# A change to a kernel

A Trainium2 kernel in raw Bass. Each change is traced through the code before it is run; then its result is given, and at the end why.

## The inputs

The reference program's inputs, by name, type and shape:

~~~text
dense_ctx: float32 [512, 16]
ids: int32 [512, 39]
tbl_0: float32 [1000, 16]
tbl_1: float32 [12500, 16]
tbl_2: float32 [1000, 16]
tbl_3: float32 [12500, 16]
tbl_4: float32 [12500, 16]
tbl_5: float32 [12500, 16]
tbl_6: float32 [125000, 16]
tbl_7: float32 [1250, 16]
tbl_8: float32 [125000, 16]
tbl_9: float32 [12500, 16]
tbl_10: float32 [1250, 16]
tbl_11: float32 [12500, 16]
tbl_12: float32 [125000, 16]
tbl_13: float32 [12500, 16]
tbl_14: float32 [1000, 16]
tbl_15: float32 [125000, 16]
tbl_16: float32 [125000, 16]
tbl_17: float32 [1000, 16]
tbl_18: float32 [1250, 16]
tbl_19: float32 [1250, 16]
tbl_20: float32 [125000, 16]
tbl_21: float32 [1000, 16]
tbl_22: float32 [125000, 16]
tbl_23: float32 [12500, 16]
tbl_24: float32 [125000, 16]
tbl_25: float32 [12500, 16]
tbl_26: float32 [1250, 16]
tbl_27: float32 [12500, 16]
tbl_28: float32 [12500, 16]
tbl_29: float32 [1000, 16]
tbl_30: float32 [1000, 16]
tbl_31: float32 [12500, 16]
tbl_32: float32 [125000, 16]
tbl_33: float32 [1000, 16]
tbl_34: float32 [1000, 16]
tbl_35: float32 [12500, 16]
tbl_36: float32 [1250, 16]
tbl_37: float32 [12500, 16]
tbl_38: float32 [125000, 16]
W_top1: float32 [272, 512]
b_top1: float32 [512]
W_top2: float32 [512, 256]
b_top2: float32 [256]
W_top3: float32 [256, 1]
L0_rec_W0: float32 [1521, 128]
L0_rec_W1: float32 [4992, 128]
~~~

## The kernel

This version passes the check below. Parts that the changes do not touch are left out, as marked.

~~~python
from contextlib import ExitStack
import concourse.bass as bass
from concourse import mybir
F32 = mybir.dt.float32
F32R = mybir.dt.float32r
BF16 = mybir.dt.bfloat16
F16 = mybir.dt.float16
I32 = mybir.dt.int32
ALU = mybir.AluOpType
ACT = mybir.ActivationFunctionType
P = 128
B, NF, D, O = 512, 39, 16, 128
CTX, H1, H2 = 16, 512, 256
TILE = 128
TILES = B // TILE
PAIRS = NF * (NF + 1) // 2
KT = -(-PAIRS // P)
REM = PAIRS - (KT - 1) * P
LEAP = 32
R = 3 * NF
COLS = 512
GROUPS = TILE * D // COLS
GB = COLS // D
BB = P // D
SUB = GB // BB
HALVES = 2
HB = BB // HALVES
HP = P // HALVES
MX = NF + 1
SELS = KT + 1
GS = TILES * GROUPS
M1, M2 = H1 // P, H2 // P
STEP = KT
BACK = STEP - 1
ROWS0 = 2 * NF
TURNED = R + BACK
EARLY = 32
CHUNKS = 4
NR = 9
NL = 2
NE = 2
CH = GS * CHUNKS
LOOK_P = 125
LOOK_T = 2
LOOK_S = 8
MID_S = 10
PARTS = 3
UNREAD = 8
def tiles_of(i):
    return (0,) if i == 0 else (2 * i - 1, 2 * i)
def right_index(c):
    return c // CHUNKS * (CHUNKS - 1) + max(c % CHUNKS - 1, 0)
def right_chunk(rc):
    return rc // (CHUNKS - 1) * CHUNKS + 1 + rc % (CHUNKS - 1)
def turns_first(q):
    return q % GROUPS == GROUPS - 1 and q < GS - 1
L2_SHARE = 6
def layer2_part(c):
    t, i = c // (GROUPS * CHUNKS) - 1, c % (GROUPS * CHUNKS) - (CHUNKS + 1)
    if t < 0 or t == TILES - 1 or i < 0:
        return None
    m0 = i * L2_SHARE
    return (t, m0, min(m0 + L2_SHARE, NF)) if m0 < NF else None
def mlp_tile(q):
    return q // GROUPS - 1 if q % GROUPS == GROUPS - 1 and q >= GROUPS else None
def turn_entries():
    tile = [[("tile", t, b) for b in range(4)] for t in range(TILES)]
    e = [[("e", q, 0)] for q in range(GS)]
    z = [[("z", q, j) for j in range(SUB)] for q in range(GS)]
    out = tile[0]
    for q in range(GS):
        out = out + (tile[q // GROUPS + 1] if turns_first(q) else []) + (z[q - 1] if q else []) + e[q]
    return out + z[GS - 1]
def field(m):
    return (m - BACK) % NF
def cin_tower(nc, A, out):
    ctx = ExitStack()
    with ctx:
        def sb(name, shape, dt=F32):
            return ctx.enter_context(nc.sbuf_tensor(name, shape, dt))
        def sem(name):
            return ctx.enter_context(nc.semaphore(name))
        def windows(ap, offset, *dims):
            return bass.AP(ap.tensor, ap.offset + offset, [ap.ap[0]] + [list(d) for d in dims])
# ... lines 85 to 87 left out
        looked = [look + mid, look]
        def in_banks(t):
            ends = [0, NL1, NL1 + NM][:len(looked) - t + 1]
            cuts = sorted(set(range(0, ends[-1], 4)) | set(ends))
            return [(n0 // 4, n0 % 4 * TILE, n0, n1) for n0, n1 in zip(cuts, cuts[1:])]
        def gathered(t, f0, f1):
            return sum(1 for f in range(f0, f1) if t >= LOOK_T or f not in looked[t])
        ident = sb("ident", [P, P])
# ... lines 96 to 105 left out
        wt1_ctx = sb("wt1_ctx", [CTX, H1])
        wt2 = sb("wt2", [P, M1, H2])
        wt3 = sb("wt3", [P, M2])
        b1 = sb("b1", [P, M1])
        b2 = sb("b2", [P, M2])
        ctx_t = sb("ctx_t", [CTX, B])
        ids = sb("ids", [P, TILES, NF], I32)
        emb = sb("emb", [P, NE, NF * D])
        ext = sb("ext", [P, D, TURNED])
        turned_room = [sb(f"turned{p}", [P, GROUPS, COLS]) for p in range(2)]
        turned = [there[0:TURNED, :, :] for there in turned_room]
        left = [sb(f"left{p}", [R, COLS]) for p in range(NL)]
        prod0 = [sb(f"prod0{p}", [ROWS0, COLS]) for p in range(2)]
        right_all = sb("right", [P, NR * 2, COLS])
        right = [right_all[:, 2 * p:2 * p + 2, :] for p in range(NR)]
        x1_sb = [sb(f"x1_sb{p}", [P, SUB, O]) for p in range(2)]
        diag = [sb(f"diag{p}", [P, SUB, HB, MX]) for p in range(2)]
        z_all = sb("z_sb", [P, 2, MX, TILE])
        z_sb = [z_all[:, p] for p in range(2)]
# ... lines 125 to 140 left out
        from_ctx = sb("from_ctx", [P, M1, B])
# ... lines 142 to 159 left out
        w0_parts = sb("w0_parts", [P, KT, 2, O], F32R)
        place_all = sb("place", [P, 3, STEP * R], F32R)
        place = [place_all[:, p, :] for p in range(3)]
        bank = [ctx.enter_context(nc.psum_tensor(f"bank{n}", [P, 512], F32)) for n in range(8)]
        ps_x = bank[0:2]
        ps_turn = bank[2:5]
        ps_mlp = bank[5]
        ps_left = bank[6:8]
        ps_place = [bank[n][0:R, :].rearrange("r (k h o) -> r k h o", k=2, o=O) for n in range(4)]
        ps_look_ids = bank[4:8]
        ps_look = bank[4:6]
        ps_mid = bank[6]
        ps_fields = bank[0]
        ps_ctx = bank[1]
        ps_last1 = [bank[n][:, 0:TILE] for n in (6, 7, 0, 1)]
        ps_last2 = bank[2:2 + M2]
        ps_last_y = bank[4]
        turn_order = turn_entries()
        def turn_bank(*entry):
            return ps_turn[turn_order.index(entry) % 3]
        def x_bank(q):
            return ps_x[q % 2]
        s_ids = sem("s_ids")
        s_look_tbl = sem("s_look_tbl")
# ... lines 184 to 197 left out
        s_look_ids_sb = sem("s_look_ids_sb")
        s_look_hot = sem("s_look_hot")
        s_look = sem("s_look")
        s_look_emb = sem("s_look_emb")
# ... lines 202 to 205 left out
        s_ctx_in = sem("s_ctx_in")
# ... lines 207 to 215 left out
        s_ones = sem("s_ones")
        s_gather_early = [sem(f"s_gather_early{t}") for t in range(TILES)]
        s_gather = [sem(f"s_gather{t}") for t in range(TILES)]
        s_ext = sem("s_ext")
        s_turn = sem("s_turn")
        s_turned_a = sem("s_turned_a")
        s_turned_d = sem("s_turned_d")
        s_left_in = [sem(f"s_left_in{p}") for p in range(NL)]
        s_right_in = [sem(f"s_right_in{p}") for p in range(NR)]
        s_left_ps = sem("s_left_ps")
        s_shift = sem("s_shift")
        s_left_first = sem("s_left_first")
        s_prod = sem("s_prod")
        s_l1 = sem("s_l1")
        s_x1 = sem("s_x1")
        s_m = sem("s_m")
        s_diag = sem("s_diag")
        s_z = sem("s_z")
        s_z_sb = sem("s_z_sb")
        s_r2 = sem("s_r2")
        s_r2_sb = sem("s_r2_sb")
        s_ctx = sem("s_ctx")
        s_from_ctx = sem("s_from_ctx")
# ... lines 239 to 244 left out
        s_y_sb = sem("s_y_sb")
# ... lines 246 to 248 left out
        def _(sp):
            sp.dma_start(ids[:, :, :], A["ids"].rearrange("(t p) f -> p t f", p=P)).then_inc(s_ids, 16)
            sp.dma_start(ident[:, :], A["ident"]).then_inc(s_ident, 16)
            sp.dma_start(sel[:, :, :], A["sel"][0:NF, :, :].bitcast(BF16)).then_inc(s_sel, 16)
            sp.dma_start(w0, A["w0"].rearrange("p k o -> p (k o)")).then_inc(s_w0, 16)
            sp.dma_start(w0_mirror, A["w0_mirror"].rearrange("p k o -> p (k o)")).then_inc(s_w0, 16)
            for n, f in enumerate(look):
                sp.dma_start(look_tbl[:, n, :, :], A[f"tbl_{f}"].rearrange("(p s) d -> p s d", s=LOOK_S)).then_inc(s_look_tbl, 16)
            for n, f in enumerate(mid):
                sp.dma_start(mid_tbl[:, n, :, :], A[f"tbl_{f}"].rearrange("(p s) d -> p s d", s=MID_S)).then_inc(s_mid_tbl, 16)
            sp.dma_start(wt1_ctx[:, :], A["wt1_ctx"]).then_inc(s_ctx_in, 16)
            sp.dma_start(ctx_t[:, :], A["ctx_t"]).then_inc(s_ctx_in, 16)
            sp.dma_start(b1[:, :], A["b1"]).then_inc(s_ctx_in, 16)
            sp.dma_start(w1[:, :, :], A["w1"]).then_inc(s_w1, 16)
            sp.dma_start(wt1[:, :, :], A["wt1"]).then_inc(s_wt, 16)
            sp.dma_start(wt2[:, :, :], A["wt2"]).then_inc(s_wt, 16)
            sp.dma_start(wt3[:, :], A["wt3"]).then_inc(s_wt, 16)
            sp.dma_start(b2[:, :], A["b2"]).then_inc(s_wt, 16)
            def load_left(q):
                t, g = divmod(q, GROUPS)
                if q > NL:
                    sp.wait_ge(s_left_ps, q - NL)
                for i in range(3):
                    sp.dma_start(left[q % NL][i * NF:(i + 1) * NF, :],
                                 turned[t % 2][BACK + STEP * i:BACK + STEP * i + NF, g, :],
                                 ).then_inc(s_left_in[q % NL], 16)
            def load_right(c):
                q, i = divmod(c, CHUNKS)
                t, g = divmod(q, GROUPS)
                rc = right_index(c)
                if rc >= NR:
                    sp.wait_ge(s_l1, right_chunk(rc - NR) + 1)
                for n, k in enumerate(tiles_of(i)):
                    sp.dma_start(right[rc % NR][0:R, n, :], turned[t % 2][k:k + R, g, :]).then_inc(s_right_in[rc % NR], 16)
            for q in range(GS):
                if q % GROUPS == 0:
                    sp.wait_ge(s_turned_a, 2 * (q // GROUPS + 1))
                    sp.wait_ge(s_turned_d, 2 * (q // GROUPS + 1))
                if q > 0:
                    load_left(q)
                for i in range(1, CHUNKS):
                    load_right(q * CHUNKS + i)
            sp.wait_ge(s_y_sb, TILES)
            sp.dma_start(out.rearrange("b o -> o b"), y_sb[:, :]).then_inc(s_out, 16)
            sp.wait_ge(s_out, 16)
        @block.gpsimd
        def _(pool):
            nc.gpsimd.iota(number_i[:, :], pattern=[[0, 1]], base=0, channel_multiplier=1).then_inc(s_look_first, 1)
            nc.gpsimd.iota(look_first[:, 0:1], pattern=[[0, 1]], base=0, channel_multiplier=LOOK_S).then_inc(s_look_first, 1)
            nc.gpsimd.iota(look_first[:, 1:2], pattern=[[0, 1]], base=0, channel_multiplier=MID_S).then_inc(s_look_first, 1)
            nc.gpsimd.iota(places_i, pattern=[[1, STEP * R]], base=0, channel_multiplier=0).then_inc(s_places, 1)
            pool.wait_ge(s_ids, 16)
            for t in range(TILES):
                if t >= NE:
                    pool.wait_ge(s_ext, 3 * (t - NE + 1))
                for f in range(NF):
                    if gathered(t, f, f + 1) == 0:
                        continue
                    nc.gpsimd.indirect_dma_start(
                        out=emb[:, t % NE, f * D:(f + 1) * D], out_offset=None, in_=A[f"tbl_{f}"],
                        in_offset=bass.IndirectOffsetOnAxis(ap=ids[:, t, f:f + 1], axis=0),
                    ).then_inc(s_gather_early[t] if f < EARLY else s_gather[t], 16)
        def take_turned(copy, t, b):
            return copy(turned[t % 2][:, :, :].rearrange("r g (j d b) -> r d (g j) b", d=D, b=HB)[:, b * 4:(b + 1) * 4, :, :],
                        turn_bank("tile", t, b)[0:TURNED, :].rearrange("r (d n b) -> r d n b", d=4, b=HB))
        @block.scalar
        def _(act):
            def extend(t, f0, f1):
                fields = emb[:, t % NE, :].rearrange("p (f d) -> p d f", d=D)
                thrice = ext[:, :, BACK:TURNED].rearrange("p d (i f) -> p i d f", i=3)
                nc.scalar.copy(thrice[:, :, :, f0:f1], fields[:, :, f0:f1].unsqueeze(1).to_broadcast([P, 3, D, f1 - f0]),
                               ).then_inc(s_ext, 1)
            def extend_early(t):
                if t:
                    act.wait_ge(s_turn, 4 * t)
                if t < LOOK_T:
                    act.wait_ge(s_look_emb, sum(len(looked[u]) for u in range(t + 1)))
                act.wait_ge(s_gather_early[t], 16 * gathered(t, 0, EARLY))
                extend(t, 0, EARLY)
            def extend_late(t):
                act.wait_ge(s_gather[t], 16 * gathered(t, EARLY, NF))
                extend(t, EARLY, NF)
                nc.scalar.copy(ext[:, :, 0:BACK], emb[:, t % NE, :].rearrange("p (f d) -> p d f", d=D)[:, :, NF - BACK:NF],
                               ).then_inc(s_ext, 1)
            def take_turned_a(t):
                for b in (0, 2):
                    act.wait_ge(s_turn, 4 * t + b + 1)
                    take_turned(nc.scalar.copy, t, b).then_inc(s_turned_a, 1)
            def take_left(q):
                act.wait_ge(s_left_in[q % NL], 48 * ((q + 1) // NL))
                if q >= 2:
                    act.wait_ge(s_prod, (q - 1) * CHUNKS)
                nc.scalar.copy(ps_left[q % 2][0:R, :], left[q % NL][0:R, :]).then_inc(s_left_ps, 1)
            def take_x1(q):
                act.wait_ge(s_l1, (q + 1) * CHUNKS)
                nc.scalar.copy(x1_sb[q % 2][:, :, :],
                               x_bank(q)[:, :].rearrange("p (j o) -> p j o", j=SUB)).then_inc(s_x1, 1)
            def take_z(q, j):
                act.wait_ge(s_z, q * SUB + j + 1)
                t, g = divmod(q, GROUPS)
                n, h = divmod(j, HALVES)
                b0 = g * GB + n * 2 * BB
                nc.scalar.copy(z_sb[t % 2][:, :, b0:b0 + 2 * BB].rearrange("n m (i h b) -> n h i b m", i=2, h=HALVES)[:, h],
                               turn_bank("z", q, j)[:, 0:BB * MX].rearrange("n (i b m) -> n i b m", i=2, m=MX)).then_inc(s_z_sb, 1)
            def take_r2(t):
                act.wait_ge(s_r2, t + 1)
                nc.scalar.copy(r2_sb[:, :], ps_mlp[:, 0:TILE]).then_inc(s_r2_sb, 1)
            def take_h1(t):
                act.wait_ge(s_h1_sum, t + 1)
                nc.scalar.activation(h1_sb[:, :, :], h1_sum[:, :, :], ACT.Relu).then_inc(s_h1_sb, 1)
            def take_h2(t):
                act.wait_ge(s_h2, t + 1)
                for m in range(M2):
                    last = nc.scalar.activation(h2_sb[:, m, :], ps_mlp[:, m * TILE:(m + 1) * TILE], ACT.Relu,
                                                bias=b2[:, m:m + 1])
                last.then_inc(s_h2_sb, 1)
            def take_y(t):
                act.wait_ge(s_y, t + 1)
                nc.scalar.copy(y_sb[:, t * TILE:(t + 1) * TILE], ps_mlp[0:1, 0:TILE]).then_inc(s_y_sb, 1)
# ... lines 368 to 386 left out
            act.wait_ge(s_mid_tbl, 16 * NM)
            nc.scalar.copy(mid_parts[:, :, :, 0, :], mid_tbl[:, :, :, :]).then_inc(s_mid_part, 1)
            act.wait_ge(s_mid_rest, 1)
            nc.scalar.copy(mid_parts[:, :, :, 1, :], mid_tbl[:, :, :, :]).then_inc(s_mid_part, 1)
            act.wait_ge(s_placed, KT)
            for n, ps in enumerate(ps_place):
                k0, k1 = 2 * n, min(2 * n + 2, KT)
                nc.scalar.copy(wr[:, k0:k1, :], ps[:, 0:k1 - k0, 0, :]).then_inc(s_wr_a, 1)
            extend_early(0)
            extend_late(0)
            take_turned_a(0)
            act.wait_ge(s_ctx_in, 16 * 3)
            act.wait_ge(s_wt, 16 * 4)
            for q in range(GS):
                for i in range(CHUNKS):
                    c = q * CHUNKS + i
                    before = layer2_part(c - 1) if c else None
                    if before and before[2] == NF:
                        take_r2(before[0])
                    if i == 0 and turns_first(q):
                        extend_late(q // GROUPS + 1)
                    if q > 0 and i == 0:
                        take_x1(q - 1)
                    if i == 0 and turns_first(q):
                        take_turned_a(q // GROUPS + 1)
                    if q > 0 and mlp_tile(q - 1) is not None and i == 0:
                        take_h2(mlp_tile(q - 1))
                    if q == 0:
                        act.wait_ge(s_ctx, i + 1)
                        nc.scalar.activation(from_ctx[:, i, :], ps_ctx[:, :], ACT.Identity,
                                             bias=b1[:, i:i + 1]).then_inc(s_from_ctx, 1)
                    if i == 1 and q < GS - 1:
                        take_left(q + 1)
                    if q > 0 and 1 <= i < 3:
                        take_z(q - 1, 2 * i - 2)
                        take_z(q - 1, 2 * i - 1)
                    if q > 0 and mlp_tile(q - 1) is not None and i == 2:
                        take_y(mlp_tile(q - 1))
                    if mlp_tile(q) is not None and i == 2:
                        take_h1(mlp_tile(q))
                    if i == CHUNKS - 1 and turns_first(q + 1):
                        extend_early((q + 1) // GROUPS + 1)
            take_x1(GS - 1)
            take_h2(TILES - 2)
            take_y(TILES - 2)
            for j in range(SUB):
                take_z(GS - 1, j)
            take_r2(TILES - 1)
            for m in range(M1):
                act.wait_ge(s_h1, TILES - 1 + m + 1)
                nc.scalar.activation(h1_sb[:, m, :], ps_last1[m], ACT.Relu, bias=b1[:, m:m + 1]).then_inc(s_h1_sb, 1)
            for m in range(M2):
                act.wait_ge(s_h2, TILES - 1 + m + 1)
                nc.scalar.activation(h2_sb[:, m, :], ps_last2[m][:, 0:TILE], ACT.Relu,
                                     bias=b2[:, m:m + 1]).then_inc(s_h2_sb, 1)
# ... lines 442 to 444 left out
        def _(dve):
            def take_turned_d(t):
                for b in (1, 3):
                    dve.wait_ge(s_turn, 4 * t + b + 1)
                    take_turned(nc.vector.tensor_copy, t, b).then_inc(s_turned_d, 1)
            def multiply(c):
                if c >= CH:
                    return
                q, i = divmod(c, CHUNKS)
                t, g = divmod(q, GROUPS)
                if i == 0:
                    if q:
                        dve.wait_ge(s_left_ps, q)
                    else:
                        dve.wait_ge(s_left_first, 1)
                    if q >= 2:
                        dve.wait_ge(s_l1, (q - 2) * CHUNKS + 1)
                    nc.vector.tensor_tensor(prod0[q % 2][:, :], turned[t % 2][0:ROWS0, g, :], ps_left[q % 2][0:ROWS0, :],
                                            ALU.mult).then_inc(s_prod, 1)
                    return
                rc = right_index(c)
                dve.wait_ge(s_right_in[rc % NR], 32 * (rc // NR + 1))
                nc.vector.tensor_tensor(right[rc % NR][0:R], right[rc % NR][0:R],
                                        ps_left[q % 2][0:R, :].unsqueeze(1).to_broadcast([R, 2, COLS]),
                                        ALU.mult).then_inc(s_prod, 1)
            def spread(q, j):
                if j == 0:
                    dve.wait_ge(s_m, q + 1)
                if q >= 2:
                    dve.wait_ge(s_z, (q - 2) * SUB + j // 2 * 2 + 2)
                e_m = turn_bank("e", q, 0)[:, j * NF:(j + 1) * NF].unsqueeze(1)
                nc.vector.tensor_tensor(diag[q % 2][:, j, :, 0:NF], e_m.to_broadcast([P, HB, NF]),
                                        own[:, :].unsqueeze(2).to_broadcast([P, HB, NF]),
                                        ALU.mult).then_inc(s_diag, 1)
            def add_ctx(t):
                dve.wait_ge(s_h1, t + 1)
                dve.wait_ge(s_from_ctx, M1)
                nc.vector.tensor_tensor(h1_sum[:, :, :], ps_mlp[:, :].rearrange("p (m b) -> p m b", m=M1),
                                        from_ctx[:, :, t * TILE:(t + 1) * TILE], ALU.add).then_inc(s_h1_sum, 1)
# ... lines 484 to 486 left out
                def step(last, n):
                    last.then_inc(s_where, 1)
                    dve.wait_ge(s_where, n)
# ... lines 490 to 510 left out
            def meet(k2):
                r = P if k2 < KT - 1 else REM
                if k2 >= 3:
                    dve.wait_ge(s_placed, k2 - 2)
                nc.vector.tensor_scalar(place[k2 % 3][0:r, :], places[0:r, :], where[11][0:r, k2:k2 + 1], None,
                                        ALU.is_equal).then_inc(s_place, 1)
            def compare(t, n):
                nc.vector.tensor_scalar(look_hot[:, n, :, :], look_ids[t][:, :, :], float(n), look_first_f[:, 0:1],
                                        ALU.subtract, ALU.is_equal).then_inc(s_look_hot, 1)
            def compare_mid(n):
                nc.vector.tensor_scalar(mid_hot[:, n, :, :], mid_ids[:, :, :], float(n), look_first_f[:, 1:2],
                                        ALU.subtract, ALU.is_equal).then_inc(s_mid_hot, 1)
            def add_parts(t, ps, fields):
                for n, f in enumerate(fields):
                    nc.vector.tensor_reduce(emb[:, t, f * D:(f + 1) * D],
                                            ps[:, n * PARTS * D:(n + 1) * PARTS * D].rearrange("b (a d) -> b d a", d=D),
                                            mybir.AxisListType.X, ALU.add).then_inc(s_look_emb, 1)
            def take_look(t):
                dve.wait_ge(s_look, t + 1)
                add_parts(t, ps_look[t], look)
# ... lines 531 to 585 left out
            add_parts(0, ps_mid, mid)
            for k2 in range(4, KT):
                meet(k2)
            dve.wait_ge(s_placed, KT)
            for n, ps in enumerate(ps_place):
                k0, k1 = 2 * n, min(2 * n + 2, KT)
                dve.wait_ge(s_wr_a, n + 1)
                nc.vector.tensor_tensor(wr[:, k0:k1, :], wr[:, k0:k1, :], ps[:, 0:k1 - k0, 1, :], ALU.add).then_inc(s_wr_d, 1)
            dve.wait_ge(s_look_ids_sb, len(in_banks(0)) + len(in_banks(1)))
            for n in range(LOOK_S):
                compare(1, n)
            take_turned_d(0)
            for c in range(3):
                multiply(c)
            for q in range(GS):
                for i in range(CHUNKS):
                    c = q * CHUNKS + i
                    if q > 0 and i == 0:
                        for j in range(SUB):
                            spread(q - 1, j)
                    if i == 0 and turns_first(q):
                        take_turned_d(q // GROUPS + 1)
                    if i == 2 and mlp_tile(q) is not None:
                        add_ctx(mlp_tile(q))
                    multiply(c + 3)
                    if q == 1 and i == 3:
                        take_look(1)
            for j in range(SUB):
                spread(GS - 1, j)
        @block.tensor
        def _(pe):
            def take_turn(*entry):
                e = turn_order.index(entry)
                if e >= 3:
                    kind, n, j = turn_order[e - 3]
                    if kind == "tile":
                        pe.wait_ge(s_turned_d if j % 2 else s_turned_a, 2 * n + j // 2 + 1)
                    elif kind == "e":
                        pe.wait_ge(s_diag, (n + 1) * SUB)
                    else:
                        pe.wait_ge(s_z_sb, n * SUB + j + 1)
                return turn_bank(*entry)
            def turn_tile(t):
                for b in range(4):
                    ps = take_turn("tile", t, b)
                    if b == 0:
                        pe.wait_ge(s_ext, 3 * (t + 1))
                    for d in range(4):
                        last = nc.tensor.transpose(ps[0:TURNED, d * TILE:(d + 1) * TILE], ext[:, b * 4 + d, :], ident[:, :])
                    last.then_inc(s_turn, 1)
            def layer1(c):
                q, i = divmod(c, CHUNKS)
                x = x_bank(q)
                r = R if i else ROWS0
                if i == 0 and q == 1:
                    pe.wait_ge(s_from_ctx, M1)
                if i == 0 and q >= 2:
                    pe.wait_ge(s_x1, q - 1)
                pe.wait_ge(s_prod, c + 1)
                for n, k in enumerate(tiles_of(i)):
                    prod = right[right_index(c) % NR][0:r, n, :] if i else prod0[q % 2][:, :]
                    for j in range(SUB):
                        last = nc.tensor.matmul(x[:, j * O:(j + 1) * O], prod[:, j * P:(j + 1) * P], wr[0:r, k, :],
                                                start=(k == 0 and j == 0), stop=(k == KT - 1 and j == SUB - 1))
                last.then_inc(s_l1, 1)
            def turn_e(q):
                t, g = divmod(q, GROUPS)
                ps = take_turn("e", q, 0)
                for j in range(SUB):
                    last = nc.tensor.transpose(ps[:, j * NF:(j + 1) * NF], turned[t % 2][0:NF, g, j * P:(j + 1) * P],
                                               ident[0:NF, 0:NF])
                last.then_inc(s_m, 1)
            def interact(q, n):
                if n == 0:
                    pe.wait_ge(s_x1, q + 1)
                z = [take_turn("z", q, 2 * n + h) for h in range(HALVES)]
                for i in range(2):
                    j = 2 * n + i
                    pe.wait_ge(s_diag, q * SUB + j + 1)
                    for h in range(HALVES):
                        rows = slice(h * HP, (h + 1) * HP)
                        last = nc.tensor.matmul(z[h][:, i * HB * MX:(i + 1) * HB * MX], x1_sb[q % 2][rows, j, :],
                                                diag[q % 2][rows, j, :, :].rearrange("p b m -> p (b m)"), start=True, stop=True)
                        if i == 1:
                            last.then_inc(s_z, 1)
            def layer2(t, m0, m1):
                if m0 == 0:
                    pe.wait_ge(s_z_sb, (t + 1) * (GROUPS * SUB))
                    if t:
                        pe.wait_ge(s_y_sb, t)
                for m in range(m0, m1):
                    last = nc.tensor.matmul(ps_mlp[:, 0:TILE], w1[:, field(m), :], z_sb[t % 2][:, m, :],
                                            start=(m == 0), stop=(m == NF - 1))
                if m1 == NF:
                    last.then_inc(s_r2, 1)
            def hidden1(t):
                pe.wait_ge(s_r2_sb, t + 1)
                for m in range(M1):
                    o, w = ps_mlp[:, m * TILE:(m + 1) * TILE], slice(m * P, (m + 1) * P)
                    nc.tensor.matmul(o, wt1[:, 0, w], z_sb[t % 2][:, NF, :], start=True, stop=False)
                    last = nc.tensor.matmul(o, wt1[:, 1, w], r2_sb[:, :], start=False, stop=True)
                last.then_inc(s_h1, 1)
            def hidden2(t):
                pe.wait_ge(s_h1_sb, t + 1)
                for m in range(M2):
                    for c in range(M1):
                        last = nc.tensor.matmul(ps_mlp[:, m * TILE:(m + 1) * TILE], wt2[:, c, m * P:(m + 1) * P],
                                                h1_sb[:, c, :], start=(c == 0), stop=(c == M1 - 1))
                last.then_inc(s_h2, 1)
            def output(t):
                pe.wait_ge(s_h2_sb, t + 1)
                for c in range(M2):
                    last = nc.tensor.matmul(ps_mlp[0:1, 0:TILE], wt3[:, c:c + 1], h2_sb[:, c, :],
                                            start=(c == 0), stop=(c == M2 - 1))
                last.then_inc(s_y, 1)
            def broadcast_ids(t):
                for n, f in enumerate(looked[t]):
                    nc.tensor.matmul(ps_look_ids[n // 4][0:LOOK_P, n % 4 * TILE:(n % 4 + 1) * TILE],
                                     ids_f[:, t, f:f + 1].to_broadcast([P, LOOK_P]), ident[:, :],
                                     start=True, stop=True).then_inc(s_look_ids, 1)
            def look_up(t):
                pe.wait_ge(s_look_part, 2)
                pe.wait_ge(s_look_rest, 2)
                for i in range(LOOK_S):
                    pe.wait_ge(s_look_hot, t * LOOK_S + i + 1)
                    for n in range(NL1):
                        last = nc.tensor.matmul(ps_look[t][:, n * PARTS * D:(n + 1) * PARTS * D], look_hot[:, i, n, :],
                                                look_parts[:, n, i, :, :].rearrange("p a d -> p (a d)"),
                                                start=(i == 0 and n == 0), stop=(i == LOOK_S - 1 and n == NL1 - 1))
                last.then_inc(s_look, 1)
            def look_up_mid():
                pe.wait_ge(s_mid_part, 2)
                pe.wait_ge(s_mid_rest, 2)
                pe.wait_ge(s_mid_hot, MID_S)
                for i in range(MID_S):
                    for n in range(NM):
                        last = nc.tensor.matmul(ps_mid[:, n * PARTS * D:(n + 1) * PARTS * D], mid_hot[:, i, n, :],
                                                mid_parts[:, n, i, :, :].rearrange("p a d -> p (a d)"),
                                                start=(i == 0 and n == 0), stop=(i == MID_S - 1 and n == NM - 1))
                last.then_inc(s_mid, 1)
            def place_weights(k2):
                r = P if k2 < KT - 1 else REM
                pe.wait_ge(s_place, k2 + 1)
                for k in range(KT):
                    last = nc.tensor.matmul(ps_place[k // 2][:, k % 2].rearrange("r h o -> r (h o)"),
                                            place[k2 % 3][0:r, k * R:(k + 1) * R],
                                            w0_parts[0:r, k2, :, :].rearrange("p h o -> p (h o)"),
                                            start=(k2 == 0 and k % 2 == 0),
                                            stop=(k2 == KT - 1 and (k % 2 == 1 or k == KT - 1)))
                last.then_inc(s_placed, 1)
# ... lines 736 to 751 left out
            look_up_mid()
            for k2 in range(2, KT):
                place_weights(k2)
            look_up(1)
            pe.wait_ge(s_wr_a, len(ps_place))
            pe.wait_ge(s_wr_d, len(ps_place))
            pe.wait_ge(s_ext, 1)
            for n in range(UNREAD):
                nc.tensor.matmul(ps_ctx[:, :], w0_parts[:, 0, 0, :], w0_parts[:, 0:2, :, :].rearrange("p k h o -> p (k h o)"),
                                 start=True, stop=True)
            pe.wait_ge(s_ident, 16)
            pe.wait_ge(s_ones, 2)
            turn_tile(0)
            pe.wait_ge(s_shift, 3)
            pe.wait_ge(s_turned_a, 2)
            pe.wait_ge(s_turned_d, 2)
            nc.tensor.matmul(ps_left[0][0:R, :], shift[:, :], turned[0][0:NF, 0, :], start=True, stop=True).then_inc(s_left_first, 1)
            pe.wait_ge(s_ctx_in, 16 * 3)
            pe.wait_ge(s_w1, 16)
            pe.wait_ge(s_wt, 16 * 4)
            for q in range(GS):
                for i in range(CHUNKS):
                    c = q * CHUNKS + i
                    layer1(c)
                    if i == 0 and turns_first(q):
                        turn_tile(q // GROUPS + 1)
                    if q == 0:
                        if i:
                            pe.wait_ge(s_from_ctx, i)
                        nc.tensor.matmul(ps_ctx[:, :], wt1_ctx[:, i * P:(i + 1) * P], ctx_t[:, :],
                                         start=True, stop=True).then_inc(s_ctx, 1)
                    if q > 0 and 1 <= i < 3:
                        interact(q - 1, i - 1)
                    if i == 3:
# ... lines 786 to 821 left out
_TABLES = [f"tbl_{f}" for f in range(NF)]
def _places():
    return ([[(row, k)] for k in range(KT - 1) for row in range(P)]
            + [[(row + LEAP * place, KT - 1) for place in range(3)] for row in range(REM)])
def _left(row):
    low = 3 * LEAP
    return row % LEAP if row < low else LEAP + (row - low) % (NF - LEAP)
_PAIRS = [(m, n) for n in range(NF) for m in range(n + 1)]
def _first_order():
    return {place: pair for pair, places in zip(_PAIRS, _places()) for place in places}
# ... lines 832 to 859 left out
    orders = {"w0": _shared_order(), "w0f": _first_order()}
# ... lines 861 to 900 left out
def kernel(**inputs):
    import concourse.bacc as _bacc
    from concourse.bass_utils import run_bass_kernel_spmd as _run
    nc = _bacc.Bacc("TRN2", target_bir_lowering=False, num_devices=1)
    arrays, args = {}, {}
    for name, a in _laid_out(inputs).items():
        arrays[f"in_{name}"] = a
        args[name] = nc.dram_tensor(f"in_{name}", a.shape, mybir.dt.from_np(a.dtype), kind="ExternalInput").ap()
    y = nc.dram_tensor("out_y", (B, 1), F32, kind="ExternalOutput").ap()
    cin_tower(nc, args, y)
    return _run(nc, [arrays], core_ids=[0]).results[0]["out_y"]
~~~

## The check

Each version is built for the chip and then run in the instruction-level simulator with its race detector on. The run must end, and the outputs must be finite and agree with the reference within bounds. A version can fail by a data race, a semaphore race, a deadlock, NaN or inf, wrong values, a read of memory that it has not written, or a refusal by the build. The simulator fills memory that was never written with NaN and refuses most reads of bytes that still belong to an earlier tile.

## Change 1, to the kernel above

~~~diff
--- before.py
+++ after.py
@@ -34,7 +34,8 @@
 BACK = STEP - 1
 ROWS0 = 2 * NF
 TURNED = R + BACK
-EARLY = 32
+EARLY = NF - BACK
+EXT = 5
 CHUNKS = 4
 NR = 9
 NL = 2
@@ -45,7 +46,7 @@
 LOOK_S = 8
 MID_S = 10
 PARTS = 3
-UNREAD = 8
+UNREAD = 5
 def tiles_of(i):
     return (0,) if i == 0 else (2 * i - 1, 2 * i)
 def right_index(c):
@@ -54,6 +55,8 @@
     return rc // (CHUNKS - 1) * CHUNKS + 1 + rc % (CHUNKS - 1)
 def turns_first(q):
     return q % GROUPS == GROUPS - 1 and q < GS - 1
+def turn_chunk(q):
+    return 0 if q < GROUPS else 1
 L2_SHARE = 6
 def layer2_part(c):
     t, i = c // (GROUPS * CHUNKS) - 1, c % (GROUPS * CHUNKS) - (CHUNKS + 1)
@@ -170,13 +173,23 @@
         ps_look = bank[4:6]
         ps_mid = bank[6]
         ps_fields = bank[0]
-        ps_ctx = bank[1]
+        ps_ctx = [bank[7], bank[6], bank[1], bank[7]]
+        ps_unread = bank[0]
+        ps_right_first = [bank[4], bank[3]]
         ps_last1 = [bank[n][:, 0:TILE] for n in (6, 7, 0, 1)]
         ps_last2 = bank[2:2 + M2]
         ps_last_y = bank[4]
         turn_order = turn_entries()
         def turn_bank(*entry):
             return ps_turn[turn_order.index(entry) % 3]
+        def z_bank(q, j):
+            return ps_mlp if (q, j) == (GS - 1, SUB - 1) else turn_bank("z", q, j)
+        def z_copy(copy, q, j):
+            t, g = divmod(q, GROUPS)
+            n, h = divmod(j, HALVES)
+            b0 = g * GB + n * 2 * BB
+            return copy(z_sb[t % 2][:, :, b0:b0 + 2 * BB].rearrange("n m (i h b) -> n h i b m", i=2, h=HALVES)[:, h],
+                        z_bank(q, j)[:, 0:BB * MX].rearrange("n (i b m) -> n i b m", i=2, m=MX))
         def x_bank(q):
             return ps_x[q % 2]
         s_ids = sem("s_ids")
@@ -216,6 +229,7 @@
         s_ones = sem("s_ones")
         s_gather_early = [sem(f"s_gather_early{t}") for t in range(TILES)]
         s_gather = [sem(f"s_gather{t}") for t in range(TILES)]
+        s_gather_last = [sem(f"s_gather_last{t}") for t in range(TILES)]
         s_ext = sem("s_ext")
         s_turn = sem("s_turn")
         s_turned_a = sem("s_turned_a")
@@ -225,6 +239,8 @@
         s_left_ps = sem("s_left_ps")
         s_shift = sem("s_shift")
         s_left_first = sem("s_left_first")
+        s_right_first = sem("s_right_first")
+        s_left_first_sb = sem("s_left_first_sb")
         s_prod = sem("s_prod")
         s_l1 = sem("s_l1")
         s_x1 = sem("s_x1")
@@ -232,6 +248,7 @@
         s_diag = sem("s_diag")
         s_z = sem("s_z")
         s_z_sb = sem("s_z_sb")
+        s_z_last = sem("s_z_last")
         s_r2 = sem("s_r2")
         s_r2_sb = sem("s_r2_sb")
         s_ctx = sem("s_ctx")
@@ -266,6 +283,8 @@
             sp.dma_start(b2[:, :], A["b2"]).then_inc(s_wt, 16)
             def load_left(q):
                 t, g = divmod(q, GROUPS)
+                if q == NL:
+                    sp.wait_ge(s_prod, 2)
                 if q > NL:
                     sp.wait_ge(s_left_ps, q - NL)
                 for i in range(3):
@@ -287,7 +306,8 @@
                 if q > 0:
                     load_left(q)
                 for i in range(1, CHUNKS):
-                    load_right(q * CHUNKS + i)
+                    if (q, i) != (0, 1):
+                        load_right(q * CHUNKS + i)
             sp.wait_ge(s_y_sb, TILES)
             sp.dma_start(out.rearrange("b o -> o b"), y_sb[:, :]).then_inc(s_out, 16)
             sp.wait_ge(s_out, 16)
@@ -300,36 +320,37 @@
             pool.wait_ge(s_ids, 16)
             for t in range(TILES):
                 if t >= NE:
-                    pool.wait_ge(s_ext, 3 * (t - NE + 1))
+                    pool.wait_ge(s_ext, EXT * (t - NE + 1))
                 for f in range(NF):
                     if gathered(t, f, f + 1) == 0:
                         continue
                     nc.gpsimd.indirect_dma_start(
                         out=emb[:, t % NE, f * D:(f + 1) * D], out_offset=None, in_=A[f"tbl_{f}"],
                         in_offset=bass.IndirectOffsetOnAxis(ap=ids[:, t, f:f + 1], axis=0),
-                    ).then_inc(s_gather_early[t] if f < EARLY else s_gather[t], 16)
+                    ).then_inc(s_gather_early[t] if f < EARLY else s_gather[t] if f < NF - 1 else s_gather_last[t], 16)
         def take_turned(copy, t, b):
             return copy(turned[t % 2][:, :, :].rearrange("r g (j d b) -> r d (g j) b", d=D, b=HB)[:, b * 4:(b + 1) * 4, :, :],
                         turn_bank("tile", t, b)[0:TURNED, :].rearrange("r (d n b) -> r d n b", d=4, b=HB))
         @block.scalar
         def _(act):
-            def extend(t, f0, f1):
+            def extend_early(t, i):
+                if i == 0:
+                    if t:
+                        act.wait_ge(s_turn, 4 * t)
+                    if t < LOOK_T:
+                        act.wait_ge(s_look_emb, sum(len(looked[u]) for u in range(t + 1)))
+                    act.wait_ge(s_gather_early[t], 16 * gathered(t, 0, EARLY))
                 fields = emb[:, t % NE, :].rearrange("p (f d) -> p d f", d=D)
-                thrice = ext[:, :, BACK:TURNED].rearrange("p d (i f) -> p i d f", i=3)
-                nc.scalar.copy(thrice[:, :, :, f0:f1], fields[:, :, f0:f1].unsqueeze(1).to_broadcast([P, 3, D, f1 - f0]),
-                               ).then_inc(s_ext, 1)
-            def extend_early(t):
-                if t:
-                    act.wait_ge(s_turn, 4 * t)
-                if t < LOOK_T:
-                    act.wait_ge(s_look_emb, sum(len(looked[u]) for u in range(t + 1)))
-                act.wait_ge(s_gather_early[t], 16 * gathered(t, 0, EARLY))
-                extend(t, 0, EARLY)
-            def extend_late(t):
-                act.wait_ge(s_gather[t], 16 * gathered(t, EARLY, NF))
-                extend(t, EARLY, NF)
-                nc.scalar.copy(ext[:, :, 0:BACK], emb[:, t % NE, :].rearrange("p (f d) -> p d f", d=D)[:, :, NF - BACK:NF],
-                               ).then_inc(s_ext, 1)
+                nc.scalar.copy(ext[:, :, BACK + i * NF:BACK + i * NF + EARLY], fields[:, :, 0:EARLY]).then_inc(s_ext, 1)
+            def extend_late(t, f0, f1):
+                fields = emb[:, t % NE, :].rearrange("p (f d) -> p d f", d=D)
+                nc.scalar.copy(windows(ext[:, :, :], f0 - EARLY, (NF, 4), (TURNED, D), (1, f1 - f0)),
+                               fields[:, :, f0:f1].unsqueeze(1).to_broadcast([P, 4, D, f1 - f0])).then_inc(s_ext, 1)
+            def extend_rest(t):
+                act.wait_ge(s_gather[t], 16 * gathered(t, EARLY, NF - 1))
+                extend_late(t, EARLY, NF - 1)
+                act.wait_ge(s_gather_last[t], 16)
+                extend_late(t, NF - 1, NF)
             def take_turned_a(t):
                 for b in (0, 2):
                     act.wait_ge(s_turn, 4 * t + b + 1)
@@ -345,11 +366,11 @@
                                x_bank(q)[:, :].rearrange("p (j o) -> p j o", j=SUB)).then_inc(s_x1, 1)
             def take_z(q, j):
                 act.wait_ge(s_z, q * SUB + j + 1)
-                t, g = divmod(q, GROUPS)
-                n, h = divmod(j, HALVES)
-                b0 = g * GB + n * 2 * BB
-                nc.scalar.copy(z_sb[t % 2][:, :, b0:b0 + 2 * BB].rearrange("n m (i h b) -> n h i b m", i=2, h=HALVES)[:, h],
-                               turn_bank("z", q, j)[:, 0:BB * MX].rearrange("n (i b m) -> n i b m", i=2, m=MX)).then_inc(s_z_sb, 1)
+                z_copy(nc.scalar.copy, q, j).then_inc(s_z_sb, 1)
+            def take_ctx(m):
+                act.wait_ge(s_ctx, m + 1)
+                nc.scalar.activation(from_ctx[:, m, :], ps_ctx[m][:, :], ACT.Identity,
+                                     bias=b1[:, m:m + 1]).then_inc(s_from_ctx, 1)
             def take_r2(t):
                 act.wait_ge(s_r2, t + 1)
                 nc.scalar.copy(r2_sb[:, :], ps_mlp[:, 0:TILE]).then_inc(s_r2_sb, 1)
@@ -392,10 +413,17 @@
             for n, ps in enumerate(ps_place):
                 k0, k1 = 2 * n, min(2 * n + 2, KT)
                 nc.scalar.copy(wr[:, k0:k1, :], ps[:, 0:k1 - k0, 0, :]).then_inc(s_wr_a, 1)
-            extend_early(0)
-            extend_late(0)
+            act.wait_ge(s_ctx_in, 16 * 3)
+            take_ctx(0)
+            take_ctx(1)
+            for i in range(3):
+                extend_early(0, i)
+            extend_rest(0)
             take_turned_a(0)
-            act.wait_ge(s_ctx_in, 16 * 3)
+            act.wait_ge(s_left_first, 1)
+            nc.scalar.copy(left[0][0:R, :], ps_left[0][0:R, :]).then_inc(s_left_first_sb, 1)
+            take_ctx(2)
+            take_ctx(3)
             act.wait_ge(s_wt, 16 * 4)
             for q in range(GS):
                 for i in range(CHUNKS):
@@ -403,33 +431,35 @@
                     before = layer2_part(c - 1) if c else None
                     if before and before[2] == NF:
                         take_r2(before[0])
-                    if i == 0 and turns_first(q):
-                        extend_late(q // GROUPS + 1)
                     if q > 0 and i == 0:
                         take_x1(q - 1)
-                    if i == 0 and turns_first(q):
+                    if turns_first(q) and i == turn_chunk(q):
                         take_turned_a(q // GROUPS + 1)
                     if q > 0 and mlp_tile(q - 1) is not None and i == 0:
                         take_h2(mlp_tile(q - 1))
-                    if q == 0:
-                        act.wait_ge(s_ctx, i + 1)
-                        nc.scalar.activation(from_ctx[:, i, :], ps_ctx[:, :], ACT.Identity,
-                                             bias=b1[:, i:i + 1]).then_inc(s_from_ctx, 1)
-                    if i == 1 and q < GS - 1:
+                    if i == 1 and q < GS - 1 and not turns_first(q):
                         take_left(q + 1)
+                    if turns_first(q + 1) and q >= GROUPS and 1 <= i < 3:
+                        extend_early((q + 1) // GROUPS + 1, i - 1)
                     if q > 0 and 1 <= i < 3:
                         take_z(q - 1, 2 * i - 2)
                         take_z(q - 1, 2 * i - 1)
+                    if turns_first(q + 1) and q < GROUPS and i == 2:
+                        extend_early(1, 0)
+                        extend_early(1, 1)
+                    if i == turn_chunk(q) + 1 and turns_first(q):
+                        take_left(q + 1)
                     if q > 0 and mlp_tile(q - 1) is not None and i == 2:
                         take_y(mlp_tile(q - 1))
                     if mlp_tile(q) is not None and i == 2:
                         take_h1(mlp_tile(q))
                     if i == CHUNKS - 1 and turns_first(q + 1):
-                        extend_early((q + 1) // GROUPS + 1)
+                        extend_early((q + 1) // GROUPS + 1, 2)
+                        extend_rest((q + 1) // GROUPS + 1)
             take_x1(GS - 1)
             take_h2(TILES - 2)
             take_y(TILES - 2)
-            for j in range(SUB):
+            for j in (0, 2):
                 take_z(GS - 1, j)
             take_r2(TILES - 1)
             for m in range(M1):
@@ -463,7 +493,15 @@
                                             ALU.mult).then_inc(s_prod, 1)
                     return
                 rc = right_index(c)
-                dve.wait_ge(s_right_in[rc % NR], 32 * (rc // NR + 1))
+                if rc == 0:
+                    dve.wait_ge(s_left_first_sb, 1)
+                    for n in range(2):
+                        dve.wait_ge(s_right_first, n + 1)
+                        last = nc.vector.tensor_tensor(right[0][0:R, n, :], ps_right_first[n][0:R, :], left[0][0:R, :],
+                                                       ALU.mult)
+                    last.then_inc(s_prod, 1)
+                    return
+                dve.wait_ge(s_right_in[rc % NR], 32 * (rc // NR + (1 if rc % NR else 0)))
                 nc.vector.tensor_tensor(right[rc % NR][0:R], right[rc % NR][0:R],
                                         ps_left[q % 2][0:R, :].unsqueeze(1).to_broadcast([R, 2, COLS]),
                                         ALU.mult).then_inc(s_prod, 1)
@@ -586,13 +624,15 @@
             add_parts(0, ps_mid, mid)
             for k2 in range(4, KT):
                 meet(k2)
+            dve.wait_ge(s_look_ids_sb, len(in_banks(0)) + len(in_banks(1)))
+            for n in range(LOOK_S // 2):
+                compare(1, n)
             dve.wait_ge(s_placed, KT)
             for n, ps in enumerate(ps_place):
                 k0, k1 = 2 * n, min(2 * n + 2, KT)
                 dve.wait_ge(s_wr_a, n + 1)
                 nc.vector.tensor_tensor(wr[:, k0:k1, :], wr[:, k0:k1, :], ps[:, 0:k1 - k0, 1, :], ALU.add).then_inc(s_wr_d, 1)
-            dve.wait_ge(s_look_ids_sb, len(in_banks(0)) + len(in_banks(1)))
-            for n in range(LOOK_S):
+            for n in range(LOOK_S // 2, LOOK_S):
                 compare(1, n)
             take_turned_d(0)
             for c in range(3):
@@ -603,20 +643,28 @@
                     if q > 0 and i == 0:
                         for j in range(SUB):
                             spread(q - 1, j)
-                    if i == 0 and turns_first(q):
+                    if turns_first(q) and i == turn_chunk(q):
                         take_turned_d(q // GROUPS + 1)
                     if i == 2 and mlp_tile(q) is not None:
                         add_ctx(mlp_tile(q))
-                    multiply(c + 3)
+                    if turns_first(q) and turn_chunk(q) == 1 and i in (1, 2):
+                        if i == 2:
+                            multiply(c + 2)
+                            multiply(c + 3)
+                    else:
+                        multiply(c + 3)
                     if q == 1 and i == 3:
                         take_look(1)
             for j in range(SUB):
                 spread(GS - 1, j)
+            for j in (1, 3):
+                dve.wait_ge(s_z, (GS - 1) * SUB + j + 1)
+                z_copy(nc.vector.tensor_copy, GS - 1, j).then_inc(s_z_last, 1)
         @block.tensor
         def _(pe):
             def take_turn(*entry):
                 e = turn_order.index(entry)
-                if e >= 3:
+                if e >= 3 and entry != ("z", GS - 1, SUB - 1):
                     kind, n, j = turn_order[e - 3]
                     if kind == "tile":
                         pe.wait_ge(s_turned_d if j % 2 else s_turned_a, 2 * n + j // 2 + 1)
@@ -624,12 +672,12 @@
                         pe.wait_ge(s_diag, (n + 1) * SUB)
                     else:
                         pe.wait_ge(s_z_sb, n * SUB + j + 1)
-                return turn_bank(*entry)
+                return z_bank(*entry[1:]) if entry[0] == "z" else turn_bank(*entry)
             def turn_tile(t):
                 for b in range(4):
                     ps = take_turn("tile", t, b)
                     if b == 0:
-                        pe.wait_ge(s_ext, 3 * (t + 1))
+                        pe.wait_ge(s_ext, EXT * (t + 1))
                     for d in range(4):
                         last = nc.tensor.transpose(ps[0:TURNED, d * TILE:(d + 1) * TILE], ext[:, b * 4 + d, :], ident[:, :])
                     last.then_inc(s_turn, 1)
@@ -659,6 +707,8 @@
                 if n == 0:
                     pe.wait_ge(s_x1, q + 1)
                 z = [take_turn("z", q, 2 * n + h) for h in range(HALVES)]
+                if (q, n) == (GS - 1, 1):
+                    pe.wait_ge(s_y_sb, TILES - 1)
                 for i in range(2):
                     j = 2 * n + i
                     pe.wait_ge(s_diag, q * SUB + j + 1)
@@ -670,7 +720,11 @@
                             last.then_inc(s_z, 1)
             def layer2(t, m0, m1):
                 if m0 == 0:
-                    pe.wait_ge(s_z_sb, (t + 1) * (GROUPS * SUB))
+                    if t < TILES - 1:
+                        pe.wait_ge(s_z_sb, (t + 1) * (GROUPS * SUB))
+                    else:
+                        pe.wait_ge(s_z_sb, TILES * GROUPS * SUB - 2)
+                        pe.wait_ge(s_z_last, 2)
                     if t:
                         pe.wait_ge(s_y_sb, t)
                 for m in range(m0, m1):
@@ -723,6 +777,9 @@
                                                 mid_parts[:, n, i, :, :].rearrange("p a d -> p (a d)"),
                                                 start=(i == 0 and n == 0), stop=(i == MID_S - 1 and n == NM - 1))
                 last.then_inc(s_mid, 1)
+            def part_of_ctx(m):
+                nc.tensor.matmul(ps_ctx[m][:, :], wt1_ctx[:, m * P:(m + 1) * P], ctx_t[:, :],
+                                 start=True, stop=True).then_inc(s_ctx, 1)
             def place_weights(k2):
                 r = P if k2 < KT - 1 else REM
                 pe.wait_ge(s_place, k2 + 1)
@@ -752,12 +809,19 @@
             look_up_mid()
             for k2 in range(2, KT):
                 place_weights(k2)
-            look_up(1)
+            pe.wait_ge(s_ctx_in, 16 * 3)
+            part_of_ctx(0)
+            pe.wait_ge(s_look_emb, len(looked[0]))
+            part_of_ctx(1)
             pe.wait_ge(s_wr_a, len(ps_place))
             pe.wait_ge(s_wr_d, len(ps_place))
+            part_of_ctx(2)
+            look_up(1)
+            pe.wait_ge(s_from_ctx, 2)
+            part_of_ctx(3)
             pe.wait_ge(s_ext, 1)
             for n in range(UNREAD):
-                nc.tensor.matmul(ps_ctx[:, :], w0_parts[:, 0, 0, :], w0_parts[:, 0:2, :, :].rearrange("p k h o -> p (k h o)"),
+                nc.tensor.matmul(ps_unread[:, :], w0_parts[:, 0, 0, :], w0_parts[:, 0:2, :, :].rearrange("p k h o -> p (k h o)"),
                                  start=True, stop=True)
             pe.wait_ge(s_ident, 16)
             pe.wait_ge(s_ones, 2)
@@ -766,20 +830,17 @@
             pe.wait_ge(s_turned_a, 2)
             pe.wait_ge(s_turned_d, 2)
             nc.tensor.matmul(ps_left[0][0:R, :], shift[:, :], turned[0][0:NF, 0, :], start=True, stop=True).then_inc(s_left_first, 1)
-            pe.wait_ge(s_ctx_in, 16 * 3)
+            for n, k in enumerate(tiles_of(1)):
+                nc.tensor.matmul(ps_right_first[n][0:R, :], ident[0:TURNED, k:k + R], turned[0][0:TURNED, 0, :],
+                                 start=True, stop=True).then_inc(s_right_first, 1)
             pe.wait_ge(s_w1, 16)
             pe.wait_ge(s_wt, 16 * 4)
             for q in range(GS):
                 for i in range(CHUNKS):
                     c = q * CHUNKS + i
                     layer1(c)
-                    if i == 0 and turns_first(q):
+                    if turns_first(q) and i == turn_chunk(q):
                         turn_tile(q // GROUPS + 1)
-                    if q == 0:
-                        if i:
-                            pe.wait_ge(s_from_ctx, i)
-                        nc.tensor.matmul(ps_ctx[:, :], wt1_ctx[:, i * P:(i + 1) * P], ctx_t[:, :],
-                                         start=True, stop=True).then_inc(s_ctx, 1)
                     if q > 0 and 1 <= i < 3:
                         interact(q - 1, i - 1)
                     if i == 3:
~~~

### Trace

1. Hunks, in order.
 - EARLY becomes NF-BACK = 33; EXT = 5; UNREAD = 5; turn_chunk(q) is 0 for q<4, else 1.
 - ps_ctx becomes banks 7, 6, 1, 7; the unread matmuls go to bank 0; ps_right_first is banks 4 and 3; z_bank puts z(15,3) in bank 5.
 - New semaphores: s_gather_last, s_right_first, s_left_first_sb, s_z_last.
 - SP: load_left(2) waits on s_prod 2; load_right(0,1) is dropped.
 - Pool: three gather semaphores per tile.
 - ACT: extend is split in five; ctx copies move earlier; ps_left[0] is copied to left[0]; takes are reordered.
 - DVE: the rc==0 product reads PSUM; compare(1,·) is split; multiplies are delayed at q=7 and 11; two last z copies are added.
 - PE: ctx matmuls, right_first, and turn_tile at turn_chunk.

2. Constants: PAIRS 780, KT 7, BACK 6, R 117, TURNED 123, GROUPS 4, GS 16. In `ext`, early copy i covers columns 6+39i to 38+39i with fields 0..32. The late copy starts at f0-33 with step 39, count 4: columns 0-5, 39-44, 78-83 and 117-122, fields 33..38. All 123 columns are written. The access has three free dims and the row step TURNED is right. Increments are 3+2 = 5 = EXT, so Pool and PE waits agree.

3. Does each gather wait match its increments? Fields below 33 go to early, 33..37 to s_gather, 38 to s_gather_last, and `gathered(t, EARLY, NF - 1)` counts the middle set. `act.wait_ge(s_gather_last[t], 16)` assumes that field 38 is gathered for tiles 0 and 1 too. The lists `look` and `mid` are in left-out lines, so this stays unseen.

4. ctx banks. part_of_ctx(0) writes bank 7 after place_weights(6). The id copies there can only serve tile 0's compares, which look_up_mid awaited through s_mid_hot; the copying lines are left out. Bank 6 was ps_mid, read by add_parts, and `pe.wait_ge(s_look_emb, len(looked[0]))` closes it. Bank 1 follows s_wr_a 4 and s_wr_d 4. Bank 7 is reused by ctx(3) after s_from_ctx 2. ACT writes ps_left[1] in bank 7 only after its own take_ctx(3). Layer1 of q=1 waits on s_from_ctx 4 before bank 1. Bank 0 for the unread matmuls is free after the wr waits.

5. Is there a cycle at start-up? ACT: wr copies, ctx 0 and 1, extends. PE: ctx 0 and 1, then wr waits, ctx 2, look_up(1). DVE: four compares, wr adds, four compares. ctx(1) needs only DVE's earlier add_parts; look_up(1) needs s_look_hot 16, reached by DVE without later PE work. No cycle follows. The early compares overwrite look_hot after meet(6), which had s_placed 4, issued after look_up_mid. look_up(0) lies in lines left out, but PE matmuls complete in program order, and the mid sums had to follow.

6. First right product. PE waits on s_turned_a 2 and s_turned_d 2, so banks 2, 3 and 4 are read out. `ident[0:TURNED, k:k + R]` against turned[0] gives rows 1..117 and 2..118, exactly what the dropped DMAs carried. DVE waits on s_right_first n+1 and s_left_first_sb; each product has one PSUM input and one SBUF input, both from partition 0. e(0) has index 4, bank 3. Layer1(3) needs s_prod 4, past this product; turn_e's call is left out, apparently under `if i == 3:`.

7. Counts for slot 0: rc 9 waits 32, rc 18 waits 64, matching the missing first load. The reload at rc 9 waits on s_l1 2. left[0] is written by ACT, read by c=1, then reloaded by load_left(2) after s_prod 2. take_left(2) waits 48, which is one load.

8. Bank 6 at q=0: after s_left_first, ACT copies ps_left[0] while DVE multiply(0) reads it. DVE waits on s_left_first_sb only at c=1. Is this unordered pair a fault? Both are reads, so no value depends on order in an ordinary race check. PSUM Partial Sum Buffer in the Trainium skill, however, states that ACT and DVE reads of one bank and quadrant at once collide, giving an error and wrong data. On silicon this is a real hazard; whether the check's detector counts two reads is not shown. It remains the main doubt.

9. Tile turns. At q=3 ACT does x1(2), turned(1), z(2,0), z(2,1), left(4); DVE's (4,0) at i=1 waits on s_left_ps 4, and those z need only layer1(13), long multiplied. At q=7, DVE i=0 does spread(6) and (7,3); i=1 takes turned; i=2 does add_ctx(0), (8,0), (8,1); i=3 (8,2). No chunk is lost or doubled. PE up to (7,3) needs nothing later. take_left(8) waits on 192 = 48*4, and SP passes after s_turned 6. take_r2(0) falls at (7,0), ahead. take_h1 after take_left(8) has no circle.

10. Extends: tile 1 at q=2, i=2 waits on s_look_emb, finished by take_look(1) at q=1, i=3, and on s_turn 4. Tile 2 uses q=6, i=1,2,3 after s_turn 8. emb is released by s_ext 5 and 10.

11. Last z. turn_order has 96 entries; z(15,0..2) sit at 92, 93, 94: banks 4, 2, 3. Bank 3 held e(15), released by s_diag 64. z(15,3) goes to bank 5 after s_y_sb 3. Could output(2) come later on PE? The old z(15,3) waited on z(15,0)'s copy, which ACT makes after take_y(2), so output(2) was already issued earlier. ACT takes 0 and 2, making s_z_sb 62; DVE takes 1 and 3, making s_z_last 2; layer2(3) waits on both. s_z reaches 62 and 64 as DVE awaits. The destination columns are disjoint and each engine reads its own bank.

12. Weighing: ordering of writes, counts and shapes close. Two doubts remain: the read-read meeting in bank 6, and field 38's unseen membership. The riskiest new write, right_first in banks 4 and 3, is closed by the s_turned_a and s_turned_d waits. A pass is expected; if not, a bank conflict in bank 6 would be met first.

Verdict before the run: it passes the check (chance of passing: 69 in 100).

### Result

The version failed with a data race.

~~~text
PsumBankConflict: PSUM bank conflict (core 0): Activation READ(bank6) and the earlier DVE READ(bank6) both use PSUM bank 6, partitions 0-31, and nothing orders them: the earlier instruction is DVE instruction #89 and engine Activation is only synchronized with DVE instructions through #88.
Prior Instruction I-1185 : DVE TensorTensor wait:S[s_left_first]>=1 out=[dt.float32@prod00_set:[[512, 78], [1, 512]]] in=[dt.float32@turned0_set:[[2048, 78], [1, 512]], dt.float32@bank6_set:[[512, 78], [1, 512]]] op=AluOpType.mult  update:S[s_prod]++1
Current Instruction I-749 : ACT TensorCopy wait:S[s_left_first]>=1 out=[dt.float32@left0_set:[[512, 117], [1, 512]]] in=[dt.float32@bank6_set:[[512, 117], [1, 512]]]  update:S[s_left_first_sb]++1
~~~

## Trying a fix

Step 8 found this fault: ACT's I-749 copies `ps_left[0]`, bank 6, under only `s_left_first` 1, while DVE #89, I-1185, is `multiply(0)`. ACT must first await that instruction's `s_prod` 1; `multiply(1)` and `multiply(2)` already follow `s_left_first_sb`.

~~~diff
--- before.py
+++ after.py
@@ -422,4 +422,5 @@
             take_turned_a(0)
             act.wait_ge(s_left_first, 1)
+            act.wait_ge(s_prod, 1)
             nc.scalar.copy(left[0][0:R, :], ps_left[0][0:R, :]).then_inc(s_left_first_sb, 1)
             take_ctx(2)
~~~

The ACT copy now follows DVE's first read of `ps_left[0]`, and the next DVE reads follow the copy. `multiply(0)` needs nothing from ACT past `take_turned_a(0)`, so no cycle forms, and the count 1 is met before `multiply(1)` adds another. What may still be hidden is field 38's gather for tiles 0 and 1, or the last z copies split over two engines. Both look sound, so a pass is likely. Chance of passing: 82 in 100.

The patched version failed with a data race.

~~~text
RaceCondition: Single-core race (core 0)
WRITE(bank7) without proper synchronization with prior op READ(bank7) which is Activation instruction #36, but this WRITE is only synchronized with Activation instructions through #33.
Prior Instruction I-754 : ACT Activation wait:S[s_ctx]>=4 out=[dt.float32@from_ctx_set+1536:[[2048, 128], [1, 512]]] in=[dt.float32@bank7_set:[[512, 128], [1, 512]], dt.float32@b1_set+3:[[4, 128], [1, 1]], 1, 0] func=ActivationFunctionType.Identity  update:S[s_from_ctx]++1
Current Instruction I-757 : ACT TensorCopy wait:S[s_left_in1]>=48 out=[dt.float32@bank7_set:[[512, 117], [1, 512]]] in=[dt.float32@left1_set:[[512, 117], [1, 512]]]  update:S[s_left_ps]++1
~~~

### A second try, on top of the first

The first fault is gone; another that it hid now shows. The current instruction I-757 is `take_left(1)`, writing `ps_left[1]`, bank 7. The prior one, I-754, ACT #36, is `take_ctx(3)`, reading `ps_ctx[3]`, also bank 7 since the change's list 7, 6, 1, 7. Both run on ACT, whose program order does not prove the read finished. `take_left(1)` awaits `s_left_in[1]` 48 but, as q is 1, no `s_prod`; its order reaches ACT #33 only. Step 4 rested on ACT order. A wait for `s_from_ctx` at M1 = 4 supplies the completion. Placed after `take_ctx(3)`, it covers every later ACT write. Bank 6 needs no such wait: PE awaits `s_from_ctx` 2, and `take_left(2)` awaits `s_prod` 4.

~~~diff
--- before.py
+++ after.py
@@ -426,4 +426,5 @@
             take_ctx(2)
             take_ctx(3)
+            act.wait_ge(s_from_ctx, M1)
             act.wait_ge(s_wt, 16 * 4)
             for q in range(GS):
~~~

The semaphore reaches 4 only when the fourth ctx activation completes, so the write in `take_left(1)` comes after the bank 7 read. All four increments stand earlier on ACT, and PE issues all four ctx matmuls before `turn_tile(0)`, so no cycle forms and no later increment races. What may remain are faults past q=0: the delayed multiplies at q=7 and q=11, or the z copies split between ACT and DVE. The recount finds them ordered. Chance of passing: 80 in 100.

The patched version passed the check.

The run confirms that the two waits together clear both reports; it was not run on a chip. The first wait was tested alone, the second only together with it. The first wait removes the collision of the two reads. The second makes the order that the check asks for; no run shows whether a chip would be harmed without it. The patch gives up the overlap of ACT's `left[0]` copy with `multiply(0)`, which was the first fault, and it makes ACT wait for its own fourth ctx activation before it goes on. With `s_prod` 1 awaited, the `s_left_first` wait kept beside it is redundant. The printed lines show no other place to mend.

## Why change 1 failed

The first fault is decided by the Trainium skill's PSUM page: two engines may not access one bank and quadrant together, reads included. It measured ScalarE-read with VectorE-read raising `PSUM_COLLISION`, with mostly wrong data. One signal releases both reads, so harm on a chip is likely (not run). Before the change, DVE alone read this first value, and ACT's next use of bank 6 waited on `s_prod`.

The second fault's rule comes from the second run: the check does not take ACT's program order as ordering a PSUM write after ACT's own earlier read. The read's completion must be awaited, directly or through another engine, or an explicit drain must stand between. Before the change the ctx sums lay in bank 1, which PE reused for each next ctx sum only after ACT's copy of the one before, and for layer 1 only after `s_from_ctx` 4, so no ctx read shared bank 7 with `ps_left[1]`.

The trace in hindsight. Step 8 went wrong in its closing. It found the exact pair, argued "Both are reads, so no value depends on order in an ordinary race check", quoted the collision rule against that, and left the detector's treatment open. The check's list of failures does not name a PSUM bank conflict, but the PSUM page includes reads against reads, and the result shows that the detector reports the pair as a data race. Step 12 repeated the error: it ranked the certain lack of order as a doubt beside field 38's membership, and forecast a pass, though it named bank 6 as the first failure.

Step 4 held the second fault and closed it with "only after its own take_ctx(3)". That is program order on one engine, and the run after the first try shows that the check does not accept it. Step 12's claim that the ordering of writes closes was therefore false too.

Step 6 checked the waits of the new products but passed over the order of ACT's new copy against `multiply(0)`, which step 8 alone took up. The counts in steps 2, 7 and 11 (123 columns, waits of 32 and 64, entries 92 to 94 in banks 4, 2 and 3) hold on recount, and the patched version passed without a change to them.

To carry over. When a change adds a read of a PSUM bank on a second engine, check for a wait between it and every access by the other engine to the same bank and quadrant, reads included; one producer semaphore that releases both readers does not order them. When a change moves a value into another bank, look also for a later write there by the engine that reads it, and for a wait, direct or through another engine, or an explicit drain, that shows the read complete; in this check program order on one engine does not stand in for either.
